# A change to a kernel

A Trainium2 kernel in raw Bass. Each change is traced through the code before it is run; then its result is given, and at the end why.

## The inputs

From the reference program:

~~~python
kernel_name = 'mk_cond_seq_d2_seqx_r8_4ff1f2'
~~~

The reference program's inputs, by name, type and shape:

~~~text
x: float32 [4, 256, 128]
itok_B_6_14: int32 [4]
condB_theta: float32 [4]
condB_phi: float32 [4]
L0_cond_ln_g: float32 [128]
L0_cond_ln_b: float32 [128]
L0_cond_subj_emb: float32 [32, 64]
L0_cond_hyp_w1: float32 [64, 128]
L0_cond_hyp_b1: float32 [128]
L0_cond_hyp_w2: float32 [128, 128]
L0_cond_hyp_b2: float32 [128]
L0_cond_sty_w1: float32 [128, 64]
L0_cond_sty_b1: float32 [64]
L0_cond_sty_w2: float32 [64, 256]
L0_cond_sty_b2: float32 [256]
L0_cond_router_w: float32 [128, 8]
L0_cond_exp_w1: float32 [8, 128, 512]
L0_cond_exp_b1: float32 [8, 512]
L0_cond_exp_w2: float32 [8, 512, 128]
L0_cond_exp_b2: float32 [8, 128]
~~~

## The kernel

This version passes the check below. Lines that stand in the diff are not repeated here, as marked.

~~~python
from contextlib import ExitStack
import concourse.bass as bass
from concourse import mybir
ALU = mybir.AluOpType
ACT = mybir.ActivationFunctionType
F32 = mybir.dt.float32
F32R = mybir.dt.float32r
I32 = mybir.dt.int32
U32 = mybir.dt.uint32
P = 128
B = 4
T = 256
D = 128
E = 8
FF = 512
C = FF // P
NT = B * T // P
HALF = 512
TH = HALF // P
N = B * T
# ... lines 21 to 26 stand in the diff
ANGLE = 263
# ... lines 28 to 42 stand in the diff
        def sem(name):
            return ctx.enter_context(nc.semaphore(name))
        par = sb("par", [P, NPAR])
        sub = sb("sub", [P, NSUB])
        itok_i = sb("itok_i", [SUBJECTS, B], I32)
        itok_f = sb("itok_f", [SUBJECTS, B])
        row_no = sb("row_no", [SUBJECTS, 1])
        onehot = sb("onehot", [SUBJECTS, B])
        consts = sb("consts", [P, 4])
        eps_ln, eps_time, one, half_pi = (consts[:, i:i + 1] for i in range(4))
        x_tok = sb("x_tok", [P, NT, D])
        z_tok = sb("z_tok", [P, NT, D])
        out_tok = sb("out_tok", [P, NT, D])
        tok_part = sb("tok_part", [P, NT, 6])
# ... lines 57 to 71 stand in the diff
        x_lo = sb("x_lo", [P, N], F32R)
        emb = sb("emb", [SE, B])
        hyp1 = sb("hyp1", [SH, B])
        hyp = sb("hyp", [SH, B])
        sty1 = sb("sty1", [SH // 2, B])
        gamma_raw = sb("gamma_raw", [P, B])
        beta = sb("beta", [P, B])
        sp_abs = sb("sp_abs", [P, B])
        sp_exp = sb("sp_exp", [P, B])
        sp_ln = sb("sp_ln", [P, B])
        sp_one = sb("sp_one", [P, B])
        sp_err = sb("sp_err", [P, B])
        sp_log1p = sb("sp_log1p", [P, B])
        gamma = sb("gamma", [P, B])
        router_hi = sb("router_hi", [P, E], F32R)
        router_lo = sb("router_lo", [P, E], F32R)
        logit_rows = sb("logit_rows", [E, N])
        logits = sb("logits", [P, NT, E])
        top = sb("top", [P, NT, 8])
        top_at = sb("top_at", [P, NT, 8], U32)
        top_at_f = sb("top_at_f", [P, NT, 2])
        gap = sb("gap", [P, NT])
        gap_exp = sb("gap_exp", [P, NT])
        gap_sum = sb("gap_sum", [P, NT])
        gates = sb("gates", [P, NT, 2])
        picked = sb("picked", [P, 2, NT, E])
        combine = sb("combine", [P, NT, E])
        combine_rows = sb("combine_rows", [E, N])
# ... lines 100 to 111 stand in the diff
        cos_a = sb("cos_a", [P, B])
        rot_tmp = sb("rot_tmp", [P, 2, B, D])
        rotation = sb("rotation", [P, B, D])
# ... lines 115 to 126 stand in the diff
        pool_step = sem("pool_step")
        onehot_done, consts_done, angle_done, rotation_done = (
# ... lines 129 to 136 stand in the diff
        tok_guessed, feat_guessed, h_done, x_hi_done = (
            sem("tok_guessed"), sem("feat_guessed"), sem("h_done"), sem("x_hi_done"))
# ... lines 139 to 151 stand in the diff
        ident = par[:, IDENT:IDENT + P]
        def w1(w, c):
            return w[:, c * P:(c + 1) * P]
        def w2(w, c):
            return w[:, FF + c * D:FF + (c + 1) * D]
        def half(a, n):
            return a[:, n * HALF:(n + 1) * HALF]
# ... lines 159 to 169 stand in the diff
            sp.wait_ge(gate_out, 16)
            for e in (0, 1):
                nc.sync.dma_start(gate_all[e][:], gate_dram[e:e + 1, :].partition_broadcast(P)).then_inc(gate_in[e], 16)
            def prefetch(i, s, weights=True, more=True):
# ... lines 174 to 180 stand in the diff
                    sp.wait_ge(w_lo_done, e + 1)
                    nc.sync.dma_start(w_raw[s][:], experts[bass.ds(e + 2, 1)].rearrange("e p c -> (e p) c")).then_inc(w_in[s], 16)
            prefetch(0, 0, more=False)
            prefetch(0, 1)
            with sp.Fori(1, 3) as i:
                prefetch(i, 0)
                prefetch(i, 1)
            prefetch(3, 0, weights=False)
            for b in (0, 1):
                sp.wait_ge(out_copied, b + 1)
                nc.sync.dma_start(out_view[b], out_tok[:, 2 * b:2 * b + 2, :].rearrange("p j d -> p (j d)")).then_inc(out_done, 16)
            sp.wait_ge(out_copied, 3)
            nc.sync.dma_start(out_view[2], out_tok[:, 4:6, :].rearrange("p j d -> p (j d)")).then_inc(out_done, 16)
            sp.wait_ge(out_done, 16 * B)
        @block.gpsimd
        def _(pool):
            steps = [0]
            def link(ins):
                steps[0] += 1
                ins.then_inc(pool_step, 1)
                pool.wait_ge(pool_step, steps[0])
            nc.gpsimd.dma_start(itok_i[:], itok.rearrange("(o b) -> o b", o=1).partition_broadcast(SUBJECTS)).then_inc(itok_in, 16)
            nc.gpsimd.memset(eps_ln, LN_EPS)
            nc.gpsimd.memset(eps_time, TIME_EPS)
            nc.gpsimd.memset(one, 1.0)
            nc.gpsimd.memset(half_pi, HALF_PI).then_inc(consts_done, 1)
            link(nc.gpsimd.iota(row_no[:], [[0, 1]], base=0, channel_multiplier=1, allow_small_or_imprecise_dtypes=True))
            pool.wait_ge(itok_in, 16)
            link(nc.gpsimd.tensor_copy(itok_f[:], itok_i[:]))
            nc.gpsimd.tensor_scalar(onehot[:], itok_f[:], row_no[:, 0:1], None, ALU.is_equal).then_inc(onehot_done, 1)
            pool.wait_ge(par_in, 16)
            a = par[:, ANGLE:ANGLE + B]
            link(nc.gpsimd.tensor_scalar(angle[:, 0, :], a, 0.15915494309189535, ROUND, ALU.mult, ALU.add))
            link(nc.gpsimd.tensor_scalar(angle[:, 0, :], angle[:, 0, :], ROUND, None, ALU.subtract))
            link(nc.gpsimd.tensor_scalar(angle[:, 1, :], angle[:, 0, :], TWO_PI_HI, None, ALU.mult))
            link(nc.gpsimd.tensor_scalar(angle[:, 2, :], angle[:, 0, :], TWO_PI_LO, None, ALU.mult))
            link(nc.gpsimd.tensor_tensor(angle[:, 3, :], a, angle[:, 1, :], ALU.subtract))
            link(nc.gpsimd.tensor_tensor(angle[:, 1, :], angle[:, 3, :], angle[:, 2, :], ALU.subtract))
            nc.gpsimd.tensor_scalar(angle[:, 0, :], angle[:, 1, :], PI_BELOW, -PI_BELOW, ALU.min, ALU.max).then_inc(angle_done, 1)
            pool.wait_ge(w_hi_done, 1)
            nc.gpsimd.tensor_tensor(w_lo[0][:], w_raw[0][:], w_hi[0][:].bitcast(F32), ALU.subtract).then_inc(w_lo_done, 1)
            pool.wait_ge(trig_done, 1)
            for b in range(B):
                nc.gpsimd.tensor_scalar(rot_tmp[:, 0, b, :], ident, cos_a[:, b:b + 1], None, ALU.mult)
                link(nc.gpsimd.tensor_scalar(rot_tmp[:, 1, b, :], par[:, PARTNER:PARTNER + D], sin_a[:, b:b + 1], None, ALU.mult))
            nc.gpsimd.tensor_tensor(rotation[:], rot_tmp[:, 0], rot_tmp[:, 1], ALU.add).then_inc(rotation_done, 1)
        @block.scalar
# ... lines 228 to 235 stand in the diff
                steps[0] += 1
                ins.then_inc(act_step, 1)
                act.wait_ge(act_step, steps[0])
            def copy_x_features(n):
                act.wait_ge(pe_raw, n + 1)
                nc.scalar.copy(acc[n][:], ps_aux[n][:]).then_inc(raw_copied, 1)
            def guess(n, stat, eps, ln, first, width, ready, done):
                act.wait_ge(ready, n + 1)
# ... lines 244 to 279 stand in the diff
            link(nc.scalar.activation(sp_abs[:], gamma_raw[:], ACT.Abs))
            link(nc.scalar.activation(sp_exp[:], sp_abs[:], ACT.Exp, scale=-1.0))
            nc.scalar.activation(sp_ln[:], sp_exp[:], ACT.Ln, bias=one).then_inc(softplus_parts, 1)
            guess(0, feat_stat, eps_time, feat_ln, feat_guess, 2, feat_stats, feat_guessed)
            act.wait_ge(w_in[0], 16)
            nc.scalar.copy(w_hi[0][:], w_raw[0][:]).then_inc(w_hi_done, 1)
# ... lines 286 to 308 stand in the diff
                    if not (first and s == 0):
                        act.wait_ge(layer2_done, PASS * i + s * UNITS)
# ... lines 311 to 327 stand in the diff
                    link(nc.scalar.activation(angle[:, 1, :], angle[:, 0, :], ACT.Abs))
                    nc.scalar.activation(cos_a[:], angle[:, 1, :], ACT.Sin, bias=half_pi, scale=-1.0).then_inc(trig_done, 1)
            with act.Fori(1, 3) as i:
                for k in range(PASS):
                    unit(i, k)
            for k in range(PASS):
                unit(3, k, split_next=k < UNITS)
# ... lines 335 to 341 stand in the diff
        def _(dve):
            steps = [0]
            def link(ins):
# ... lines 345 to 367 stand in the diff
                ins.then_inc(z_done, 1)
            def feature_stats(n):
                dve.wait_ge(h_done, n + 1)
                for b in (2 * n, 2 * n + 1):
                    ins = nc.vector.bn_stats(feat_part[:, b, :], h[:, b * T:(b + 1) * T])
                link(ins)
                for b in (2 * n, 2 * n + 1):
                    ins = nc.vector.bn_aggr(feat_stat[:, b, :], feat_part[:, b, :])
# ... lines 376 to 399 stand in the diff
            link(nc.vector.tensor_scalar(sp_one[:], sp_exp[:], 1.0, None, ALU.add))
# ... lines 401 to 414 stand in the diff
                dve.wait_ge(pe_logits, 1)
                link(nc.vector.tensor_copy(logits[:].rearrange("p t e -> p (t e)"), ps_aux[0][:, 0:NT * E]))
                for t in range(NT):
                    ins = nc.vector.max(top[:, t, :], logits[:, t, :])
                link(ins)
                nc.vector.tensor_tensor(gap[:], top[:, :, 1], top[:, :, 0], ALU.subtract).then_inc(gap_done, 1)
                for t in range(NT):
                    ins = nc.vector.max_index(top_at[:, t, :], top[:, t, :], logits[:, t, :])
                link(ins)
                link(nc.vector.tensor_copy(top_at_f[:], top_at[:, :, 0:2]))
                numbers = par[:, EXPERT_NO:EXPERT_NO + E].unsqueeze(1).to_broadcast([P, NT, E])
                for j in range(2):
                    nc.vector.tensor_tensor(picked[:, j], numbers, top_at_f[:, :, j:j + 1].to_broadcast([P, NT, E]),
                                            ALU.is_equal).then_inc(dve_step, 1)
                    steps[0] += 1
            def weigh_experts():
                dve.wait_ge(gap_exp_done, 1)
                link(nc.vector.tensor_scalar(gap_sum[:], gap_exp[:], 1.0, None, ALU.add))
                link(nc.vector.reciprocal(gates[:, :, 0], gap_sum[:]))
                link(nc.vector.tensor_tensor(gates[:, :, 1], gap_exp[:], gates[:, :, 0], ALU.mult))
                for j in range(2):
# ... lines 436 to 452 stand in the diff
                nc.vector.tensor_tensor(acc[n][:], acc[n][:], gated[n][:], ALU.add).then_inc(acc_done, 1)
            def unit(i, k, first=False, split_next=True):
                s, q = k // UNITS, k % 4
                u = PASS * i + k
                dve.wait_ge(act_done, u + 1)
                if not (first and k < 4):
                    dve.wait_ge(layer2_done, u - 3)
                if q == 3:
                    nc.vector.tensor_copy(hid_hi[q][:], hid[q][:]).then_inc(hi_done, 1)
                    dve.wait_ge(hi_done, 4 * i + k // 4 + 1)
                nc.vector.tensor_tensor(hid_lo[q][:], hid[q][:], hid_hi[q][:].bitcast(F32), ALU.subtract).then_inc(lo_done, 1)
                if k % UNITS == 4 and split_next:
# ... lines 465 to 495 stand in the diff
                    group_end(i, k)
# ... lines 497 to 504 stand in the diff
                for b in (2 * n, 2 * n + 1):
                    pe.wait_ge(x_in[b], 16)
                for j in range(TH):
                    ins = nc.tensor.transpose(ps_aux[n][:, j * P:(j + 1) * P], x_tok[:, n * TH + j, :], ident)
                ins.then_inc(pe_raw, 1)
            def z_transposes(n):
                pe.wait_ge(z_done, n + 1)
                for j in range(TH):
                    ins = nc.tensor.transpose(ps_out[n][:, j * P:(j + 1) * P], z_tok[:, n * TH + j, :], ident)
                ins.then_inc(pe_z, 1)
            def mlp(k, rows, weight, moving, need):
                if need:
                    pe.wait_ge(mlp_copied, need)
                nc.tensor.matmul(ps_hid[k // 5][0:rows, 8 * k:8 * k + B], weight, moving, start=True, stop=True).then_inc(pe_mlp, 1)
            def split_product(out_, hi, lo, moving_hi, moving_lo, start, stop):
                nc.tensor.matmul(out_, hi, moving_hi, start=start, stop=False)
                nc.tensor.matmul(out_, hi, moving_lo, start=False, stop=False)
                return nc.tensor.matmul(out_, lo, moving_hi, start=False, stop=stop)
            def logit_rows_of(n):
                pe.wait_ge(x_lo_done, n + 1)
                pe.wait_ge(raw_copied, n + 1)
                split_product(ps_aux[n][0:E, :], router_hi[:], router_lo[:], half(x_hi, n), half(x_lo, n), True, True).then_inc(pe_logit_rows, 1)
            def logit_transposes():
                pe.wait_ge(logit_rows_copied, 2)
                for t in range(NT):
                    ins = nc.tensor.transpose(ps_aux[0][:, t * E:(t + 1) * E], logit_rows[:, t * P:(t + 1) * P], par[0:E, IDENT:IDENT + E])
                ins.then_inc(pe_logits, 1)
            def gate_transposes():
                pe.wait_ge(combine_done, 1)
                for n in range(2):
# ... lines 535 to 545 stand in the diff
                u = PASS * i + k
                if kk % UNITS == 0:
                    pe.wait_ge(w_lo_done, 2 * i + k // UNITS + 1)
                if first and k == 4:
                    pe.wait_ge(x_lo_done, 2)
                if not (first and k < 4):
                    pe.wait_ge(act_done, u - 3)
                split_product(ps_hid[q][:], w1(w_hi[s], c), w1(w_lo[s], c), half(x_hi, n), half(x_lo, n), True, True).then_inc(layer1_done, 1)
# ... lines 554 to 615 stand in the diff
    g = lambda name: f["L0_cond_" + name]
    params = np.zeros((P, NPAR), np.float32)
    params[:, IDENT:IDENT + P] = np.eye(P)
    for d in range(P):
        params[d, PARTNER + (d ^ 1)] = 1.0 if d % 2 else -1.0
    for col, name in ((LN_G, "ln_g"), (LN_B, "ln_b"), (HYP_B1, "hyp_b1"), (HYP_B2, "hyp_b2")):
        params[:, col] = g(name)
    params[:SH // 2, STY_B1] = g("sty_b1")
    params[:, STY_BG] = g("sty_b2")[:D]
    params[:, STY_BB] = g("sty_b2")[D:]
    for d in range(P):
        params[d, ANGLE:ANGLE + B] = f["condB_theta"] if d % 4 < 2 else f["condB_phi"]
    params[:, ROUTER:ROUTER + E] = g("router_w")
    params[:, EXPERT_NO:EXPERT_NO + E] = np.arange(E)
    subnet = np.zeros((P, NSUB), np.float32)
    subnet[:, HYP_W2:HYP_W2 + SH] = g("hyp_w2")
    subnet[:, STY_W1:STY_W1 + SH // 2] = g("sty_w1")
# ... lines 633 to 645 stand in the diff
    from concourse.bass_utils import run_bass_kernel_spmd
    nc = bacc.Bacc("TRN2", target_bir_lowering=False, num_devices=1)
    arrays, args = {}, {}
    for name, a in _pack(inputs).items():
        arrays["in_" + name] = a
        args[name] = nc.dram_tensor("in_" + name, a.shape, mybir.dt.from_np(a.dtype), kind="ExternalInput").ap()
    args["out"] = nc.dram_tensor("out_y", (B, T, D), mybir.dt.from_np(np.dtype("float32")), kind="ExternalOutput").ap()
    moe_rotate(nc, **args)
    r = run_bass_kernel_spmd(nc, [arrays], core_ids=[0])
    return r.results[0]["out_y"]
~~~

## The check

Each version is built for the chip and then run in the instruction-level simulator with its race detector on. The run must end, and the outputs must be finite and agree with the reference within bounds. A version can fail by a data race, a semaphore race, a deadlock, NaN or inf, wrong values, a read of memory that it has not written, or a refusal by the build. The simulator fills memory that was never written with NaN and refuses most reads of bytes that still belong to an earlier tile.

## Change 1, to the kernel above

~~~diff
--- before.py
+++ after.py
@@ -21,6 +21,8 @@
 SUBJECTS, SE, SH = 32, 64, 128
 UNITS = 2 * C
 PASS = 2 * UNITS
+AHEAD = 3
+GATE_AT = 1
 WCOLS = FF + C * D
 IDENT, PARTNER = 0, 128
 (LN_G, LN_B, HYP_B1, HYP_B2, STY_B1, STY_BG, STY_BB) = range(256, 263)
@@ -28,15 +30,15 @@
 ROUTER = ANGLE + B
 EXPERT_NO = ROUTER + E
 NPAR = EXPERT_NO + E
-HYP_W2, STY_W1, HYP_W1, STY_W2, SUBJ, EXP_B2 = 0, 128, 192, 320, 576, 640
-NSUB = 768
+HYP_W2, STY_W1, HYP_W1, STY_W2, SUBJ = 0, 128, 192, 320, 576
+NSUB = 640
 LN_EPS, TIME_EPS, GAMMA_EPS = 1e-5, 1e-8, 1e-8
 TWO_PI_HI = 6.28125
 TWO_PI_LO = 0.0019353071795864769
 ROUND = 12582912.0
 PI_BELOW = 3.1415925
 HALF_PI = 1.5707963267948966
-def moe_rotate(nc, x, itok, params, subnet, experts, exp_b1, out):
+def moe_rotate(nc, x, itok, params, subnet, experts, biases, out):
     with ExitStack() as ctx:
         def sb(name, shape, dt=F32):
             return ctx.enter_context(nc.sbuf_tensor(name, shape, dt))
@@ -57,15 +59,15 @@
         tok_stat = sb("tok_stat", [P, NT, 2])
         tok_ln = sb("tok_ln", [P, NT])
         tok_guess = sb("tok_guess", [P, NT])
-        tok_tmp = sb("tok_tmp", [P, 3, NT])
+        tok_tmp = sb("tok_tmp", [P, 2, NT])
         tok_rstd = sb("tok_rstd", [P, NT])
         h = sb("h", [P, N])
         feat_part = sb("feat_part", [P, B, 6])
         feat_stat = sb("feat_stat", [P, B, 2])
         feat_ln = sb("feat_ln", [P, B])
         feat_guess = sb("feat_guess", [P, B])
-        feat_tmp = sb("feat_tmp", [P, 3, B])
-        feat_rstd = sb("feat_rstd", [P, B])
+        feat_tmp = sb("feat_tmp", [P, 5, B])
+        feat_shift = sb("feat_shift", [P, B])
         feat_scale = sb("feat_scale", [P, B])
         scaled = sb("scaled", [P, N])
         x_hi = sb("x_hi", [P, N], F32R)
@@ -100,12 +102,13 @@
         w_raw = [sb(f"w_raw{i}", [P, WCOLS]) for i in range(2)]
         w_hi = [sb(f"w_hi{i}", [P, WCOLS], F32R) for i in range(2)]
         w_lo = [sb(f"w_lo{i}", [P, WCOLS], F32R) for i in range(2)]
-        b1 = [sb(f"b1_{i}", [P, C]) for i in range(2)]
+        bias = [sb(f"bias{i}", [P, C + 1]) for i in range(2)]
         gate_all = [sb(f"gate_all{i}", [P, N]) for i in range(2)]
         hid = [sb(f"hid{i}", [P, HALF]) for i in range(4)]
         hid_hi = [sb(f"hid_hi{i}", [P, HALF], F32R) for i in range(4)]
         hid_lo = [sb(f"hid_lo{i}", [P, HALF], F32R) for i in range(4)]
         gated = [sb(f"gated{i}", [P, HALF]) for i in range(2)]
+        held_out = [sb(f"held_out{i}", [P, HALF]) for i in range(2)]
         acc = [sb(f"acc{i}", [P, HALF]) for i in range(2)]
         angle = sb("angle", [P, 4, B])
         sin_a = sb("sin_a", [P, B])
@@ -115,12 +118,12 @@
         ps_hid = [ctx.enter_context(nc.psum_tensor(f"ps_hid{i}", [P, HALF], F32)) for i in range(4)]
         ps_out = [ctx.enter_context(nc.psum_tensor(f"ps_out{i}", [P, HALF], F32)) for i in range(2)]
         ps_aux = [ctx.enter_context(nc.psum_tensor(f"ps_aux{i}", [P, HALF], F32)) for i in range(2)]
-        ps_final = [*ps_aux, *ps_hid[:2]]
+        ps_final = [ps_aux, ps_hid[:2]]
         gate_dram = nc.dram_tensor("gate_dram", [E, N], F32, kind="Internal").ap()
         x_in = [sem(f"x_in{b}") for b in range(B)]
         par_in, sub_in, itok_in = sem("par_in"), sem("sub_in"), sem("itok_in")
         w_in = [sem(f"w_in{i}") for i in range(2)]
-        b1_in = [sem(f"b1_in{i}") for i in range(2)]
+        bias_in = [sem(f"bias_in{i}") for i in range(2)]
         gate_in = [sem(f"gate_in{i}") for i in range(2)]
         gate_out = sem("gate_out")
         out_done = sem("out_done")
@@ -129,8 +132,8 @@
             sem("onehot_done"), sem("consts_done"), sem("angle_done"), sem("rotation_done"))
         w_lo0_done = sem("w_lo0_done")
         pe_raw, pe_z, pe_mlp = sem("pe_raw"), sem("pe_z"), sem("pe_mlp")
-        pe_logit_rows, pe_logits, pe_gates, pe_b2, pe_final = (
-            sem("pe_logit_rows"), sem("pe_logits"), sem("pe_gates"), sem("pe_b2"), sem("pe_final"))
+        pe_logit_rows, pe_logits, pe_gates, pe_final = (
+            sem("pe_logit_rows"), sem("pe_logits"), sem("pe_gates"), sem("pe_final"))
         layer1_done, layer2_done = sem("layer1_done"), sem("layer2_done")
         raw_copied, mlp_copied = sem("raw_copied"), sem("mlp_copied")
         act_step = sem("act_step")
@@ -139,13 +142,15 @@
         softplus_parts, gap_exp_done = sem("softplus_parts"), sem("gap_exp_done")
         logit_rows_copied, gates_copied = sem("logit_rows_copied"), sem("gates_copied")
         w_hi_done, w_lo_done = sem("w_hi_done"), sem("w_lo_done")
+        last_gated, held_done = sem("last_gated"), sem("held_done")
         act_done, hi_done, lo_done = sem("act_done"), sem("hi_done"), sem("lo_done")
         trig_done, out_copied = sem("trig_done"), sem("out_copied")
         dve_step = sem("dve_step")
+        styled = sem("styled")
         tok_stats, feat_stats, z_done, scaled_done, x_lo_done = (
             sem("tok_stats"), sem("feat_stats"), sem("z_done"), sem("scaled_done"), sem("x_lo_done"))
-        router_done, logits_copied, gap_done, combine_done, acc_started = (
-            sem("router_done"), sem("logits_copied"), sem("gap_done"), sem("combine_done"), sem("acc_started"))
+        router_done, logits_copied, gap_done, combine_done = (
+            sem("router_done"), sem("logits_copied"), sem("gap_done"), sem("combine_done"))
         gated_done, acc_done = sem("gated_done"), sem("acc_done")
         x_view = x.rearrange("b (p j) d -> b p (j d)", p=P)
         out_view = out.rearrange("b (p j) d -> b p (j d)", p=P)
@@ -159,11 +164,11 @@
         block = ctx.enter_context(nc.Block())
         @block.sync
         def _(sp):
-            for b in (0, 1):
+            for b in range(B):
                 nc.sync.dma_start(x_tok[:, 2 * b:2 * b + 2, :].rearrange("p j d -> p (j d)"), x_view[b]).then_inc(x_in[b], 16)
             nc.sync.dma_start(w_raw[0][:], experts[0]).then_inc(w_in[0], 16)
-            nc.sync.dma_start(b1[0][:], exp_b1[0]).then_inc(b1_in[0], 16)
-            nc.sync.dma_start(b1[1][:], exp_b1[1]).then_inc(b1_in[1], 16)
+            nc.sync.dma_start(bias[0][:], biases[0]).then_inc(bias_in[0], 16)
+            nc.sync.dma_start(bias[1][:], biases[1]).then_inc(bias_in[1], 16)
             nc.sync.dma_start(w_raw[1][:], experts[1]).then_inc(w_in[1], 16)
             sp.wait_ge(gates_copied, 2)
             nc.sync.dma_start(gate_dram, combine_rows[:]).then_inc(gate_out, 16)
@@ -174,7 +179,7 @@
                 e = 2 * i + s
                 if more:
                     sp.wait_ge(act_done, UNITS * e)
-                    nc.sync.dma_start(b1[1 - s][:], exp_b1[bass.ds(e + 1, 1)].rearrange("e p c -> (e p) c")).then_inc(b1_in[1 - s], 16)
+                    nc.sync.dma_start(bias[1 - s][:], biases[bass.ds(e + 1, 1)].rearrange("e p c -> (e p) c")).then_inc(bias_in[1 - s], 16)
                     sp.wait_ge(gated_done, 2 * e)
                     nc.sync.dma_start(gate_all[1 - s][:], gate_dram[bass.ds(e + 1, 1), :].partition_broadcast(P)).then_inc(gate_in[1 - s], 16)
                 if weights:
@@ -228,8 +233,6 @@
         def _(act):
             nc.scalar.dma_start(par[:], params).then_inc(par_in, 16)
             nc.scalar.dma_start(sub[:], subnet).then_inc(sub_in, 16)
-            for b in (2, 3):
-                nc.scalar.dma_start(x_tok[:, 2 * b:2 * b + 2, :].rearrange("p j d -> p (j d)"), x_view[b]).then_inc(x_in[b], 16)
             nc.scalar.preload_act_table_set("natural_log_exp_and_others")
             steps = [0]
             def link(ins):
@@ -244,36 +247,32 @@
                 s = slice(n * width, (n + 1) * width)
                 link(nc.scalar.activation(ln[:, s], stat[:, s, 1], ACT.Ln, bias=eps))
                 nc.scalar.activation(first[:, s], ln[:, s], ACT.Exp, scale=-0.5).then_inc(done, 1)
-            def mlp(k, dst, rows, func, bias):
+            def mlp(k, dst, rows, func, col):
                 act.wait_ge(pe_mlp, k + 1)
                 src = ps_hid[k // 5][0:rows, 8 * k:8 * k + B]
-                if bias is None:
+                if col is None:
                     ins = nc.scalar.copy(dst[:], src)
                 else:
-                    ins = nc.scalar.activation(dst[:], src, func, bias=par[0:rows, bias:bias + 1])
+                    ins = nc.scalar.activation(dst[:], src, func, bias=par[0:rows, col:col + 1])
                 ins.then_inc(mlp_copied, 1)
             def affine(n):
                 act.wait_ge(pe_z, n + 1)
                 nc.scalar.activation(half(h, n), ps_out[n][:], ACT.Identity, bias=par[:, LN_B:LN_B + 1],
                                      scale=par[:, LN_G:LN_G + 1]).then_inc(h_done, 1)
             def high_x(b):
-                act.wait_ge(scaled_done, b + 1)
+                act.wait_ge(styled, b // 2 + 1)
                 s = slice(b * T, (b + 1) * T)
-                nc.scalar.activation(x_hi[:, s], scaled[:, s], ACT.Identity, bias=beta[:, b:b + 1]).then_inc(x_hi_done, 1)
-            def high_weights(e, s):
-                act.wait_ge(w_in[s], 16 * (e // 2 + 1) if isinstance(e, int) else e)
-                nc.scalar.copy(w_hi[s][:], w_raw[s][:]).then_inc(w_hi_done, 1)
+                nc.scalar.activation(x_hi[:, s], h[:, s], ACT.Identity, bias=feat_shift[:, b:b + 1],
+                                     scale=feat_scale[:, b:b + 1]).then_inc(x_hi_done, 1)
             act.wait_ge(consts_done, 1)
             act.wait_ge(par_in, 16)
-            copy_x_features(0)
             mlp(0, emb, SE, None, None)
+            guess(0, tok_stat, eps_ln, tok_ln, tok_guess, TH, tok_stats, tok_guessed)
             mlp(1, hyp1, SH, ACT.Relu, HYP_B1)
-            guess(0, tok_stat, eps_ln, tok_ln, tok_guess, TH, tok_stats, tok_guessed)
+            guess(1, tok_stat, eps_ln, tok_ln, tok_guess, TH, tok_stats, tok_guessed)
             mlp(2, hyp, SH, ACT.Identity, HYP_B2)
-            copy_x_features(1)
+            mlp(3, sty1, SH // 2, ACT.Relu, STY_B1)
             affine(0)
-            mlp(3, sty1, SH // 2, ACT.Relu, STY_B1)
-            guess(1, tok_stat, eps_ln, tok_ln, tok_guess, TH, tok_stats, tok_guessed)
             mlp(4, gamma_raw, P, ACT.Identity, STY_BG)
             mlp(5, beta, P, ACT.Identity, STY_BB)
             act.wait_ge(mlp_copied, 6)
@@ -286,23 +285,25 @@
             affine(1)
             high_x(0)
             high_x(1)
+            copy_x_features(0)
             guess(1, feat_stat, eps_time, feat_ln, feat_guess, 2, feat_stats, feat_guessed)
             high_x(2)
             high_x(3)
+            copy_x_features(1)
             def unit(i, k, first=False, split_next=True):
                 s, q = k // UNITS, k % 4
                 u = PASS * i + k
                 if k % UNITS == 0:
-                    act.wait_ge(b1_in[s], 16 * (i + 1))
+                    act.wait_ge(bias_in[s], 16 * (i + 1))
                 act.wait_ge(layer1_done, u + 1)
-                bias = b1[s][:, k % C:k % C + 1]
+                b1 = bias[s][:, k % C:k % C + 1]
                 if q != 3:
                     if not (first and k < 4):
                         act.wait_ge(layer2_done, u - 3)
-                    nc.scalar.activation(hid_hi[q][:], ps_hid[q][:], ACT.Relu, bias=bias)
+                    nc.scalar.activation(hid_hi[q][:], ps_hid[q][:], ACT.Relu, bias=b1)
                 if not (first and k < 4):
                     act.wait_ge(lo_done, u - 3)
-                nc.scalar.activation(hid[q][:], ps_hid[q][:], ACT.Relu, bias=bias).then_inc(act_done, 1)
+                nc.scalar.activation(hid[q][:], ps_hid[q][:], ACT.Relu, bias=b1).then_inc(act_done, 1)
                 if k % UNITS == 3 and split_next:
                     n = 1 - s
                     act.wait_ge(w_in[n], 16 * (i + 1 + s))
@@ -311,17 +312,20 @@
                     nc.scalar.copy(w_hi[n][:], w_raw[n][:]).then_inc(w_hi_done, 1)
             for k in range(PASS):
                 unit(0, k, first=True)
-                if k == 0:
-                    for n in range(2):
-                        act.wait_ge(pe_logit_rows, n + 1)
-                        nc.scalar.copy(logit_rows[:, n * HALF:(n + 1) * HALF], ps_aux[n][0:E, :]).then_inc(logit_rows_copied, 1)
+                if k < 2:
+                    act.wait_ge(pe_logit_rows, k + 1)
+                    nc.scalar.copy(half(logit_rows, k), ps_aux[k][0:E, :]).then_inc(logit_rows_copied, 1)
+                if k in (5, 9):
+                    n = k // 4 - 1
+                    act.wait_ge(layer2_done, C * (n + 1))
+                    nc.scalar.copy(held_out[n][:], ps_out[n][:]).then_inc(held_done, 1)
                 if k == 3:
                     act.wait_ge(gap_done, 1)
                     nc.scalar.activation(gap_exp[:], gap[:], ACT.Exp).then_inc(gap_exp_done, 1)
-                if k == 5:
+                if k == 6:
                     for n in range(2):
                         act.wait_ge(pe_gates, n + 1)
-                        nc.scalar.copy(combine_rows[:, n * HALF:(n + 1) * HALF], ps_aux[n][0:E, :]).then_inc(gates_copied, 1)
+                        nc.scalar.copy(half(combine_rows, n), ps_aux[n][0:E, :]).then_inc(gates_copied, 1)
                 if k == 12:
                     act.wait_ge(angle_done, 1)
                     nc.scalar.activation(sin_a[:], angle[:, 0, :], ACT.Sin)
@@ -335,7 +339,7 @@
             for b in range(B):
                 act.wait_ge(pe_final, b + 1)
                 nc.scalar.copy(out_tok[:, 2 * b:2 * b + 2, :].rearrange("p j d -> p (j d)"),
-                               ps_final[b][:, 0:2 * D]).then_inc(out_copied, 1)
+                               ps_final[b // 2][b % 2][:, 0:2 * D]).then_inc(out_copied, 1)
             act.wait_ge(out_copied, 4)
             nc.scalar.dma_start(out_view[3], out_tok[:, 6:8, :].rearrange("p j d -> p (j d)")).then_inc(out_done, 16)
         @block.vector
@@ -345,23 +349,25 @@
                 steps[0] += 1
                 ins.then_inc(dve_step, 1)
                 dve.wait_ge(dve_step, steps[0])
-            def token_stats(n):
-                for t in range(n * TH, (n + 1) * TH):
+            def token_stats(tiles):
+                for t in tiles:
                     if t % 2 == 0:
                         dve.wait_ge(x_in[t // 2], 16)
                     ins = nc.vector.bn_stats(tok_part[:, t, :], x_tok[:, t, :])
-                link(ins)
+                return ins
+            def join_token_stats(n):
                 for t in range(n * TH, (n + 1) * TH):
                     ins = nc.vector.bn_aggr(tok_stat[:, t, :], tok_part[:, t, :])
                 ins.then_inc(tok_stats, 1)
-            def refine(n, stat, eps, first, tmp, rstd, width, guessed):
+            def refine(n, stat, eps, first, tmp, width, guessed):
                 s = slice(n * width, (n + 1) * width)
                 dve.wait_ge(guessed, n + 1)
-                link(nc.vector.tensor_tensor(tmp[:, 0, s], first[:, s], first[:, s], ALU.mult))
-                link(nc.vector.scalar_tensor_tensor(tmp[:, 1, s], stat[:, s, 1], eps, tmp[:, 0, s], ALU.add, ALU.mult))
-                link(nc.vector.tensor_scalar(tmp[:, 2, s], tmp[:, 1, s], -0.5, 1.5, ALU.mult, ALU.add))
-                link(nc.vector.tensor_tensor(rstd[:, s], tmp[:, 2, s], first[:, s], ALU.mult))
+                link(nc.vector.scalar_tensor_tensor(tmp[:, 0, s], stat[:, s, 1], eps, first[:, s], ALU.add, ALU.mult))
+                return nc.vector.scalar_tensor_tensor(tmp[:, 1, s], tmp[:, 0, s], -0.5, first[:, s], ALU.mult, ALU.mult)
             def normalise(n):
+                link(refine(n, tok_stat, eps_ln, tok_guess, tok_tmp, TH, tok_guessed))
+                s = slice(n * TH, (n + 1) * TH)
+                link(nc.vector.scalar_tensor_tensor(tok_rstd[:, s], tok_tmp[:, 1, s], 1.5, tok_guess[:, s], ALU.add, ALU.mult))
                 for t in range(n * TH, (n + 1) * TH):
                     ins = nc.vector.tensor_scalar(z_tok[:, t, :], x_tok[:, t, :], tok_stat[:, t, 0:1], tok_rstd[:, t:t + 1],
                                                   ALU.subtract, ALU.mult)
@@ -376,24 +382,33 @@
                 ins.then_inc(feat_stats, 1)
             def style(n):
                 s = slice(2 * n, 2 * n + 2)
-                link(nc.vector.scalar_tensor_tensor(feat_scale[:, s], gamma[:, s], GAMMA_EPS, feat_rstd[:, s], ALU.add, ALU.mult))
+                nc.vector.scalar_tensor_tensor(feat_tmp[:, 2, s], gamma[:, s], GAMMA_EPS, feat_guess[:, s], ALU.add, ALU.mult).then_inc(dve_step, 1)
+                steps[0] += 1
+                refined = refine(n, feat_stat, eps_time, feat_guess, feat_tmp, 2, feat_guessed)
+                steps[0] += 1
+                refined.then_inc(dve_step, 1)
+                link(nc.vector.tensor_tensor(feat_tmp[:, 3, s], feat_stat[:, s, 0], feat_tmp[:, 2, s], ALU.mult))
+                nc.vector.scalar_tensor_tensor(feat_tmp[:, 4, s], feat_tmp[:, 1, s], 1.5, feat_tmp[:, 3, s], ALU.add, ALU.mult)
+                link(nc.vector.scalar_tensor_tensor(feat_scale[:, s], feat_tmp[:, 1, s], 1.5, feat_tmp[:, 2, s], ALU.add, ALU.mult))
+                nc.vector.tensor_tensor(feat_shift[:, s], beta[:, s], feat_tmp[:, 4, s], ALU.subtract).then_inc(styled, 1)
+                dve.wait_ge(styled, n + 1)
                 for b in (2 * n, 2 * n + 1):
                     c = slice(b * T, (b + 1) * T)
-                    nc.vector.tensor_scalar(scaled[:, c], h[:, c], feat_stat[:, b, 0:1], feat_scale[:, b:b + 1],
-                                            ALU.subtract, ALU.mult).then_inc(scaled_done, 1)
+                    nc.vector.tensor_scalar(scaled[:, c], h[:, c], feat_scale[:, b:b + 1], feat_shift[:, b:b + 1],
+                                            ALU.mult, ALU.add).then_inc(scaled_done, 1)
             def low_x(n):
                 for b in (2 * n, 2 * n + 1):
                     c = slice(b * T, (b + 1) * T)
                     dve.wait_ge(x_hi_done, b + 1)
                     dve.wait_ge(scaled_done, b + 1)
-                    ins = nc.vector.scalar_tensor_tensor(x_lo[:, c], scaled[:, c], beta[:, b:b + 1], x_hi[:, c].bitcast(F32),
-                                                         ALU.add, ALU.subtract)
+                    ins = nc.vector.tensor_tensor(x_lo[:, c], scaled[:, c], x_hi[:, c].bitcast(F32), ALU.subtract)
                 ins.then_inc(x_lo_done, 1)
-            token_stats(0)
-            token_stats(1)
-            refine(0, tok_stat, eps_ln, tok_guess, tok_tmp, tok_rstd, TH, tok_guessed)
+            link(token_stats(range(0, 4)))
+            join_token_stats(0)
+            token_stats(range(4, 6))
             normalise(0)
-            refine(1, tok_stat, eps_ln, tok_guess, tok_tmp, tok_rstd, TH, tok_guessed)
+            link(token_stats(range(6, 8)))
+            join_token_stats(1)
             normalise(1)
             feature_stats(0)
             dve.wait_ge(softplus_parts, 1)
@@ -401,14 +416,12 @@
             link(nc.vector.scalar_tensor_tensor(sp_err[:], sp_one[:], -1.0, sp_exp[:], ALU.add, ALU.subtract))
             link(nc.vector.tensor_tensor(sp_log1p[:], sp_ln[:], sp_err[:], ALU.subtract))
             link(nc.vector.scalar_tensor_tensor(gamma[:], gamma_raw[:], 0.0, sp_log1p[:], ALU.max, ALU.add))
-            refine(0, feat_stat, eps_time, feat_guess, feat_tmp, feat_rstd, 2, feat_guessed)
             style(0)
+            low_x(0)
             feature_stats(1)
-            low_x(0)
             dve.wait_ge(par_in, 16)
             link(nc.vector.tensor_copy(router_hi[:], par[:, ROUTER:ROUTER + E]))
             nc.vector.tensor_tensor(router_lo[:], par[:, ROUTER:ROUTER + E], router_hi[:].bitcast(F32), ALU.subtract).then_inc(router_done, 1)
-            refine(1, feat_stat, eps_time, feat_guess, feat_tmp, feat_rstd, 2, feat_guessed)
             style(1)
             low_x(1)
             def pick_experts():
@@ -436,17 +449,16 @@
                     ins = nc.vector.tensor_tensor(picked[:, j], picked[:, j], gates[:, :, j:j + 1].to_broadcast([P, NT, E]), ALU.mult)
                 link(ins)
                 nc.vector.tensor_tensor(combine[:], picked[:, 0], picked[:, 1], ALU.add).then_inc(combine_done, 1)
-            def start_sum():
-                for n in range(2):
-                    dve.wait_ge(pe_b2, n + 1)
-                    ins = nc.vector.tensor_tensor(acc[n][:], ps_aux[n][:], acc[n][:], ALU.add)
-                link(ins)
-            def gate_output(i, k, g):
+            def gate_output(i, g, held=False):
                 s, n = g // 2, g % 2
-                dve.wait_ge(layer2_done, PASS * i + C * (g + 1))
+                if held:
+                    dve.wait_ge(held_done, g + 1)
+                else:
+                    dve.wait_ge(layer2_done, PASS * i + C * (g + 1))
                 if n == 0:
                     dve.wait_ge(gate_in[s], 16 * (i + 1))
-                nc.vector.tensor_tensor(gated[n][:], ps_out[n][:], half(gate_all[s], n), ALU.mult).then_inc(gated_done, 1)
+                nc.vector.scalar_tensor_tensor(gated[n][:], held_out[n][:] if held else ps_out[n][:], bias[s][:, C:C + 1],
+                                               half(gate_all[s], n), ALU.add, ALU.mult).then_inc(gated_done, 1)
             def add_output(i, g):
                 n = g % 2
                 dve.wait_ge(gated_done, 4 * i + g + 1)
@@ -465,31 +477,28 @@
                     n = 1 - s
                     dve.wait_ge(w_hi_done, 2 * i + s + 2)
                     nc.vector.tensor_tensor(w_lo[n][:], w_raw[n][:], w_hi[n][:].bitcast(F32), ALU.subtract).then_inc(w_lo_done, 1)
-            def group_end(i, k, first=False):
-                if first and k < 5:
-                    return
-                if k % 4 == 1:
-                    g = k // 4 - 1
-                    gate_output(*((i, k, g) if g >= 0 else (i - 1, k, 3)))
-                if k % 4 == 2:
-                    g = k // 4 - 1
-                    add_output(*((i, g) if g >= 0 else (i - 1, 3)))
+            def group_end(i, k):
+                i, g = (i, k // 4 - 1) if k >= 4 else (i - 1, 3)
+                if k % 4 == GATE_AT:
+                    gate_output(i, g)
+                if k % 4 == GATE_AT + 1:
+                    add_output(i, g)
             for k in range(PASS):
                 unit(0, k, first=True)
-                if k == 1:
+                if k == 2:
                     pick_experts()
                 if k == 3:
                     weigh_experts()
-                if k == 8:
-                    start_sum()
-                    gate_output(0, k, 0)
-                if k == 9:
+                if k == 10:
+                    gate_output(0, 0, held=True)
+                if k == 11:
+                    dve.wait_ge(raw_copied, 2)
                     add_output(0, 0)
-                    gate_output(0, k, 1)
-                if k == 10:
+                    gate_output(0, 1, held=True)
+                if k == 12:
                     add_output(0, 1)
-                if k > 10:
-                    group_end(0, k, first=True)
+                if k > 12:
+                    group_end(0, k)
             with dve.Fori(1, 3) as i:
                 for k in range(PASS):
                     unit(i, k)
@@ -497,8 +506,11 @@
             for k in range(PASS):
                 unit(3, k, split_next=k < UNITS)
                 group_end(3, k)
-            gate_output(3, PASS, 3)
-            add_output(3, 3)
+            dve.wait_ge(layer2_done, 4 * PASS)
+            for j in range(2):
+                c = slice(j * T, (j + 1) * T)
+                nc.vector.scalar_tensor_tensor(gated[1][:, c], ps_out[1][:, c], bias[1][:, C:C + 1],
+                                               gate_all[1][:, HALF + j * T:HALF + (j + 1) * T], ALU.add, ALU.mult).then_inc(last_gated, 1)
         @block.tensor
         def _(pe):
             def raw_transposes(n):
@@ -535,11 +547,6 @@
                     for j in range(TH):
                         ins = nc.tensor.transpose(ps_aux[n][0:E, j * P:(j + 1) * P], combine[:, n * TH + j, :], ident)
                     ins.then_inc(pe_gates, 1)
-            def second_biases():
-                for n in range(2):
-                    pe.wait_ge(gates_copied, n + 1)
-                    nc.tensor.matmul(ps_aux[n][:], sub[0:E, EXP_B2:EXP_B2 + D], combine_rows[:, n * HALF:(n + 1) * HALF],
-                                     start=True, stop=True).then_inc(pe_b2, 1)
             def layer1(i, k, first=False):
                 kk = k % PASS
                 s, n, c, q = kk // UNITS, kk // C % 2, kk % C, kk % 4
@@ -554,62 +561,64 @@
             def layer2(i, k, first=False):
                 s, n, c, q = k // UNITS, k // C % 2, k % C, k % 4
                 pe.wait_ge(lo_done, PASS * i + k + 1)
-                if c == 0 and not (first and k < UNITS):
+                if c == 0 and first and k >= UNITS:
+                    pe.wait_ge(held_done, k // C - 1)
+                if c == 0 and not first:
                     pe.wait_ge(gated_done, 4 * i + k // C - 1)
                 split_product(ps_out[n][:], w2(w_hi[s], c), w2(w_lo[s], c), hid_hi[q][:], hid_lo[q][:], c == 0, c == C - 1).then_inc(layer2_done, 1)
-            def final(n):
-                pe.wait_ge(rotation_done, 1)
-                pe.wait_ge(acc_done, 15 + n)
+            def final(n, last):
+                src = gated[1] if last else acc[n]
+                if not last:
+                    pe.wait_ge(rotation_done, 1)
+                    pe.wait_ge(acc_done, 15 - n)
                 for j in range(TH):
                     b = (n * TH + j) // 2
-                    ins = nc.tensor.matmul(ps_final[b][:, j % 2 * D:(j % 2 + 1) * D], acc[n][:, j * P:(j + 1) * P], rotation[:, b, :],
-                                           start=True, stop=True)
-                    if j % 2:
+                    if last and j % 2 == 0:
+                        pe.wait_ge(last_gated, j // 2 + 1)
+                    ins = nc.tensor.matmul(ps_final[n][j // 2][:, j % 2 * D:(j % 2 + 1) * D], src[:, j * P:(j + 1) * P],
+                                           rotation[:, b, :], start=not last and j % 2 == 0, stop=last or n == 0)
+                    if j % 2 and (last or n == 0):
                         ins.then_inc(pe_final, 1)
             pe.wait_ge(par_in, 16)
-            raw_transposes(0)
             pe.wait_ge(onehot_done, 1)
             pe.wait_ge(sub_in, 16)
             mlp(0, SE, sub[0:SUBJECTS, SUBJ:SUBJ + SE], onehot[:], 0)
+            raw_transposes(0)
             mlp(1, SH, sub[0:SE, HYP_W1:HYP_W1 + SH], emb[:], 1)
+            mlp(2, SH, sub[:, HYP_W2:HYP_W2 + SH], hyp1[:], 2)
+            mlp(3, SH // 2, sub[:, STY_W1:STY_W1 + SH // 2], hyp[:], 3)
+            z_transposes(0)
             raw_transposes(1)
-            mlp(2, SH, sub[:, HYP_W2:HYP_W2 + SH], hyp1[:], 2)
-            z_transposes(0)
-            mlp(3, SH // 2, sub[:, STY_W1:STY_W1 + SH // 2], hyp[:], 3)
             mlp(4, P, sub[0:SH // 2, STY_W2:STY_W2 + D], sty1[:], 4)
             mlp(5, P, sub[0:SH // 2, STY_W2 + D:STY_W2 + 2 * D], sty1[:], 4)
             z_transposes(1)
             pe.wait_ge(router_done, 1)
             pe.wait_ge(mlp_copied, 6)
-            logit_rows_of(0)
-            layer1(0, 0, first=True)
-            layer1(0, 1, first=True)
+            for k in range(AHEAD):
+                layer1(0, k, first=True)
+                if k == 0:
+                    logit_rows_of(0)
             for k in range(PASS):
+                layer1(0, k + AHEAD, first=True)
                 if k == 0:
-                    layer1(0, 2, first=True)
                     logit_rows_of(1)
-                    layer2(0, 0, first=True)
-                    logit_transposes()
-                    continue
-                layer1(0, k + 2, first=True)
-                if k == 1:
                     pe.wait_ge(h_done, 2)
                 layer2(0, k, first=True)
+                if k == 1:
+                    logit_transposes()
                 if k == 5:
                     gate_transposes()
-                if k == 6:
-                    second_biases()
             with pe.Fori(1, 3) as i:
                 for k in range(PASS):
-                    layer1(i, k + 2)
+                    layer1(i, k + AHEAD)
                     layer2(i, k)
             for k in range(PASS):
-                if k + 2 < PASS:
-                    layer1(3, k + 2)
+                if k + AHEAD < PASS:
+                    layer1(3, k + AHEAD)
                 layer2(3, k)
-                if k == PASS - 1:
-                    final(0)
-            final(1)
+            final(0, False)
+            final(1, False)
+            final(1, True)
 def _pack(inputs):
     import numpy as np
     f = {k: np.asarray(v) for k, v in inputs.items()}
@@ -633,13 +642,12 @@
     subnet[:SE, HYP_W1:HYP_W1 + SH] = g("hyp_w1")
     subnet[:SH // 2, STY_W2:STY_W2 + 2 * D] = g("sty_w2")
     subnet[:SUBJECTS, SUBJ:SUBJ + SE] = g("subj_emb")
-    subnet[:E, EXP_B2:EXP_B2 + D] = g("exp_b2")
     w1 = g("exp_w1")
     w2 = g("exp_w2").reshape(E, C, P, D).transpose(0, 2, 1, 3).reshape(E, P, C * D)
     experts = np.ascontiguousarray(np.concatenate([w1, w2], axis=2))
-    exp_b1 = np.ascontiguousarray(g("exp_b1").reshape(E, C, P).transpose(0, 2, 1))
+    biases = np.concatenate([g("exp_b1").reshape(E, C, P).transpose(0, 2, 1), g("exp_b2")[:, :, None]], axis=2)
     return {"x": np.ascontiguousarray(f["x"]), "itok": np.ascontiguousarray(f["itok_B_6_14"]), "params": params,
-            "subnet": subnet, "experts": experts, "exp_b1": exp_b1}
+            "subnet": subnet, "experts": experts, "biases": np.ascontiguousarray(biases)}
 def kernel(**inputs):
     import numpy as np
     import concourse.bacc as bacc
~~~

### Trace

1. The diff, hunk by hunk.
 - Constants: AHEAD=3, GATE_AT=1; EXP_B2 leaves `sub`, NSUB is 640; `biases` replaces `exp_b1`.
 - SBUF: tok_tmp has 2 planes, feat_tmp 5, feat_shift replaces feat_rstd, bias is [P, 5], held_out is two [P, 512].
 - ps_final is nested; pe_b2 and acc_started go; styled, last_gated and held_done come.
 - SP: all four x loads, and bias DMAs in the prefetch.
 - ACT: new order, high_x from h with feat_scale and feat_shift, held_out copies at k 5 and 9, gate copies at k 6.
 - DVE: split token_stats, shorter refine, rewritten style, low_x without beta, gate_output with the second bias, a last gated product.
 - PE: second_biases removed, layer 1 three units ahead, final accumulates in PSUM.
 - Pack: biases joined as [E, P, 5].

2. Buffers and shapes. SBUF grows by held_out (4 KiB per partition) and little else, while sub shrinks by 512 bytes. `biases` concatenates [8,128,4] with [8,128,1], so bias column C=4 holds exp_b2 per output feature d. ps_out has d on its partitions, so the column is the right per-partition scalar. `ps_final[b // 2][b % 2]` gives aux0, aux1, hid0, hid1. This closes.

3. Token statistics. `link(token_stats(range(0, 4)))` waits for the last bn_stats, then aggregates 0..3. Tiles 4 and 5 follow, then normalise(0), whose links complete later than those bn_stats on the same queue. `link(token_stats(range(6, 8)))` precedes the second aggregate. The x_in waits occur at t=0, 2, 4, 6. normalise(1) waits for tok_guessed 2. The Newton step is g*(1.5 - 0.5*(v+eps)*g*g): tmp0=(v+eps)g, tmp1=-0.5*tmp0*g, rstd=(tmp1+1.5)g. Correct.

4. style(n). Its first instruction is `scalar_tensor_tensor(feat_tmp[:, 2, s], gamma[:, s], GAMMA_EPS, feat_guess[:, s], ...)`. It reads feat_guess, which ACT writes in `guess(...)` by `activation(first[:, s], ln[:, s], ACT.Exp, scale=-0.5).then_inc(done, 1)`, with done = feat_guessed. Which wait orders that read? The only wait on feat_guessed is `dve.wait_ge(guessed, n + 1)`, inside refine, and refine is called on the line after the read.

5. Could another wait cover n=0? Before style(0), DVE waits softplus_parts 1 and then its own dve_step. On ACT, softplus_parts is raised by the sp_ln activation, and `guess(0, feat_stat, ...)` is issued after it. So softplus_parts says nothing about feat_guess. Between that wait and the read DVE runs four short linked operations; ACT runs a Ln, its link and an Exp. No semaphore joins the two.

6. For n=1, the DVE waits before style(1) include x_hi_done 1 and 2 in low_x(0), scaled_done, par_in and dve_step. ACT raises x_hi_done 2 in high_x(1), and guess(1) comes after copy_x_features(0), later still. feature_stats(1) raises feat_stats, which starts guess(1), with nothing coming back until refine. The read of feat_guess[:, 2:4] is therefore unordered too. Both style calls race with the ACT write; an early read would see unwritten bytes.

7. The rest of style: feat_tmp 3 = mean*tmp2, tmp 4 = (tmp1+1.5)*tmp3, feat_scale = (tmp1+1.5)*tmp2, shift = beta - tmp4. The link before each read covers tmp1 and tmp2. `dve.wait_ge(styled, n + 1)` covers shift, and feat_scale was linked. high_x waits for the same styled count. The algebra matches the earlier scale and beta.

8. Bias buffers. SP does `sp.wait_ge(act_done, UNITS * e)`, then the DMA into bias[1 - s], and only afterwards `sp.wait_ge(gated_done, 2 * e)`. At e=1, s=1 the DMA into bias[0] needs act_done 8. DVE reads `bias[s][:, C:C + 1]` with s=0 in gate_output(0, 0, held=True), after its unit k=10, so after act_done 11. Does a wait protect column 4 of bias[0]? act_done 8 covers only ACT's readers, and gated_done 2 comes after the DMA. The load of expert 2's biases is unordered with the reads for expert 0. For e=2 the wait is act_done 16, while group 3 of expert 1 is gated at k=1 of the next pass. The same hazard repeats. The omitted prefetch lines cannot move the gated_done wait ahead of this DMA.

9. held_out: ACT at k=5 waits layer2_done 4 and copies ps_out[0]; at k=9 it waits 8 and copies ps_out[1]. PE layer2(0, 8) waits held_done 1, and (0, 12) waits 2. DVE waits held_done 1 and 2. In order.

10. Progress: layer1(k+3) needs act_done k, which ACT can give. PE issues logit_rows_of(1) in trip 0, before ACT's second copy needs it; logit_transposes after layer2(0, 1) feeds DVE k=2. The gates at k=5 need combine_done from DVE k=3. No cycle appears. acc_done reaches 15, as final(0) wants; final(1) wants 14, the last odd group before the separate one. In `final(n, False)` each PSUM bank opens with start, and by the has_written bits that the Trainium skill's page on PSUM describes, j odd overwrites cleared columns on a chip.

11. Weighing. Two unordered pairs stand: the feat_guess read ahead of its wait, met early and twice, and the bias DMA against DVE's bias reads. The first is present on every schedule as a missing edge. A read of memory not yet written is possible if DVE arrives early. The race detector is forecast to report a data race first.

Verdict before the run: it fails with a data race (chance of passing: 3 in 100).

### Result

The version failed with a data race.

~~~text
RaceCondition: Single-core race (core 0)
READ(feat_guess) without proper synchronization with prior op WRITE(feat_guess) which is Activation instruction #18, but this READ is only synchronized with Activation instructions through #16.
Prior Instruction I-224 : ACT Activation wait:S[act_step]>=5 out=[dt.float32@feat_guess_set:[[4, 128], [1, 2]]] in=[dt.float32@feat_ln_set:[[4, 128], [1, 2]], 0, -0.5, 0] func=ActivationFunctionType.Exp  update:S[feat_guessed]++1
Current Instruction I-619 : DVE TensorScalarPtr wait:S[dve_step]>=13 out=[dt.float32@feat_tmp_set+8:[[20, 128], [1, 2]]] in=[dt.float32@gamma_set:[[4, 128], [1, 2]], 0.00000001, dt.float32@feat_guess_set:[[4, 128], [1, 2]]] op0=AluOpType.add reverse0=False op1=AluOpType.mult reverse1=False apply_transpose=False is_tensor_scalar_addr=False is_scalar_tensor_tensor=True is_tensor_tensor_scan=False negate_second_output=False  update:S[dve_step]++1
~~~

## Why change 1 failed

Another version passed the same check. Against the failing version (the hunks that bear on the fault; 5 others are left out):

~~~diff
--- before.py
+++ after.py
@@ -102,7 +103,7 @@
         w_raw = [sb(f"w_raw{i}", [P, WCOLS]) for i in range(2)]
         w_hi = [sb(f"w_hi{i}", [P, WCOLS], F32R) for i in range(2)]
         w_lo = [sb(f"w_lo{i}", [P, WCOLS], F32R) for i in range(2)]
-        bias = [sb(f"bias{i}", [P, C + 1]) for i in range(2)]
+        bias = [sb(f"bias{i}", [P, C]) for i in range(2)]
         gate_all = [sb(f"gate_all{i}", [P, N]) for i in range(2)]
         hid = [sb(f"hid{i}", [P, HALF]) for i in range(4)]
         hid_hi = [sb(f"hid_hi{i}", [P, HALF], F32R) for i in range(4)]
@@ -382,6 +383,7 @@
                 ins.then_inc(feat_stats, 1)
             def style(n):
                 s = slice(2 * n, 2 * n + 2)
+                dve.wait_ge(feat_guessed, n + 1)
                 nc.vector.scalar_tensor_tensor(feat_tmp[:, 2, s], gamma[:, s], GAMMA_EPS, feat_guess[:, s], ALU.add, ALU.mult).then_inc(dve_step, 1)
                 steps[0] += 1
                 refined = refine(n, feat_stat, eps_time, feat_guess, feat_tmp, 2, feat_guessed)
@@ -457,7 +459,7 @@
                     dve.wait_ge(layer2_done, PASS * i + C * (g + 1))
                 if n == 0:
                     dve.wait_ge(gate_in[s], 16 * (i + 1))
-                nc.vector.scalar_tensor_tensor(gated[n][:], held_out[n][:] if held else ps_out[n][:], bias[s][:, C:C + 1],
+                nc.vector.scalar_tensor_tensor(gated[n][:], held_out[n][:] if held else ps_out[n][:], par[:, bass.ds(EXP_B2 + 2 * i + s, 1)],
                                                half(gate_all[s], n), ALU.add, ALU.mult).then_inc(gated_done, 1)
             def add_output(i, g):
                 n = g % 2
~~~

The fault is in `style(n)`. Its first instruction reads `feat_guess[:, s]`, but the only wait on `feat_guessed` is `dve.wait_ge(guessed, n + 1)` inside `refine`, called afterwards.

The message names the first call. I-619 writes `feat_tmp_set+8`, which is plane 2 of width B = 4 at n = 0. `dve_step` 13 is the count after the `gamma` link. I-224 is the Exp of the feature `guess(0, ...)`, and `act_step` 5 is its Ln.

DVE had last learned of ACT through `softplus_parts`, raised by `sp_ln`. Ln and Exp follow it, which fits "through #16" against a write at #18. No semaphore puts the Exp before the read. The original kernel called `refine` first, and `style` read `feat_rstd`, not `feat_guess`, so the wait preceded every read of `feat_guess`.

The repair puts `dve.wait_ge(feat_guessed, n + 1)` ahead of the read. The increment is attached to the writing activation, so this cures both calls.

The deciding rule comes from the message and from the Trainium skill's architecture page: engines run independently, and unsynchronised access to the same memory is a real hazard. A chip could read `feat_guess` before it is written and spoil `feat_scale` and `feat_shift` (not run).

The trace in hindsight. Steps 4 and 5 decided it: the read before `refine`, and `softplus_parts` raised before the Exp. The message settles the n = 0 pair; the n = 1 pair in step 6 follows from the code but was not reported.

One slip is in step 4: "refine is called on the line after the read"; `steps[0] += 1` stands between. The other counts recompute, `acc_done` 15 and 14 among them.

Step 8's second race was not reached by a run. The code supports it: the DMA into `bias[0]` needs only `act_done` 8, while DVE reads column C after `act_done` 11. Step 8 speaks of "omitted prefetch lines", which is a second slip: lines 174 to 180 stand in full in the diff, so `prefetch` is printed whole. The passing version lacks this fault: `bias` shrinks to `[P, C]`, and `gate_output` reads `par`.

To carry over. When a change hoists an instruction above a helper call, or makes it read the helper's input instead of its result, check whether the wait for that input sits inside the helper. Check too that an earlier semaphore from the same engine was not raised before the write.
